# A change to a kernel

A Trainium2 kernel in raw Bass. Each change is traced through the code before it is run; then its result is given, and at the end why.

## The inputs

From the reference program:

~~~python
kernel_name = 'mk_decoder_preln_d2_seqx_r4_7f3829'
~~~

The reference program's inputs, by name, type and shape:

~~~text
x: float32 [2, 1024, 256]
ctx_1024: float32 [2, 77, 256]
mask_1x1xSxS2_ik0: int32 [1, 1, 1024, 77]
L0_attn_Wq: float32 [256, 256]
L0_attn_bq: float32 [256]
L0_attn_Wk: float32 [256, 256]
L0_attn_bk: float32 [256]
L0_attn_Wv: float32 [256, 256]
L0_attn_bv: float32 [256]
L0_attn_Wo: float32 [256, 256]
L0_attn_bo: float32 [256]
L0_xattn_fm_w: float32 [16, 16]
L0_xattn_fm_b: float32 [16]
L0_xattn_fc_w: float32 [256, 512]
L0_xattn_fc_b: float32 [256]
L0_ffn_signatures_raw: float32 [64, 256]
L0_ffn_knot_values: float32 [8]
L0_ffn_temperature: float32 [1]
L0_ffn_compress_w1: float32 [256, 64]
L0_ffn_compress_b1: float32 [64]
L0_ffn_compress_w2: float32 [64, 2]
L0_ffn_compress_b2: float32 [2]
L0_ffn_spline_w1: float32 [64, 2, 16]
L0_ffn_spline_b1: float32 [64, 16]
L0_ffn_spline_w2: float32 [64, 16, 1]
L0_ffn_spline_b2: float32 [64, 1]
L0_ffn_directions: float32 [64, 256]
L0_ffn_norm_gamma: float32 [256]
L0_ffn_norm_beta: float32 [256]
L0_ffn_output_scale: float32 [1]
L1_attn_w_attn: float32 [256, 768]
L1_attn_b_attn: float32 [768]
L1_attn_w_proj: float32 [256, 256]
L1_attn_b_proj: float32 [256]
L1_xattn_wq: float32 [256, 256]
L1_xattn_bq: float32 [256]
L1_xattn_wk: float32 [256, 256]
L1_xattn_bk: float32 [256]
L1_xattn_wv: float32 [256, 256]
L1_xattn_bv: float32 [256]
L1_xattn_wo: float32 [256, 256]
L1_xattn_bo: float32 [256]
L1_ffn_gate_w: float32 [16, 256]
L1_ffn_Wg: float32 [16, 256, 128]
L1_ffn_Wu: float32 [16, 256, 128]
L1_ffn_Wd: float32 [16, 128, 256]
L1_ffn_sg: float32 [256, 128]
L1_ffn_su: float32 [256, 128]
L1_ffn_sd: float32 [128, 256]
~~~

## The kernel

This version passes the check below. Parts that the changes do not touch are left out, as marked.

~~~python
from contextlib import ExitStack
import numpy as np
import concourse.bass as bass
from concourse import mybir
BATCH, SEQ, D = 2, 1024, 256
CTX = 77
HEADS, HD = 16, 16
P = 128
TILES = SEQ // P
DC = D // P
GROUPS = 4
HPG = HEADS // GROUPS
STRIP = 32
HALF_HEADS = P // HD
SPAN = 512
SPANS = SEQ // SPAN
TPS = SPAN // P
PARTS = 3
KSTACK = 6 * HD
EXPERTS, TOPK, INNER = 16, 4, 128
# ... lines 21 to 39 left out
DIVIDE_LAG = 2
TURN_LAG = {"b": 4, "e": 5}
SUMS_LAG = 4
UNIT_TILES = 2
UNIT_STEPS = 3
DISPATCH_START, COMBINE_START, COMBINE_LAG = 13, 12, 2
# ... lines 46 to 58 stand in the diff
AX = mybir.AxisListType
Q_PARTS = (0, 1, 2, 0, 1, 0)
K_PARTS = (0, 0, 0, 1, 1, 2)
CONSTS = {}
_at = 0
for _name, _width in (("ident", P), ("causal01", P), ("headmask", HALF_HEADS), ("sign", 1), ("iota8", 8), ("iota16", EXPERTS),
                      ("tile_ids", ROUTED_UNITS * UNIT_TILES), ("tile_ends", TILES), ("rows_out", TILES * TOPK), ("before", EXPERTS * EXPERTS),
# ... lines 66 to 70 left out
def constants():
    c = np.zeros((P, CONST_COLS), np.float32)
    def put(name, value):
        at, width = CONSTS[name]
# ... lines 75 to 93 left out
        self.sem, self.value = sem, 0
# ... lines 95 to 101 left out
        self.sem, self.value = sem, 0
# ... lines 103 to 107 left out
class Turns:
# ... lines 109 to 113 left out
        for _ in range(n):
# ... lines 115 to 119 left out
    def bank(self, k):
        return self.psum[:, self.places[k][0], :]
    def vacant(self, k):
        i, before, _ = self.places[k]
        return self.emptied[i], before
    def fills(self, k):
        return self.filled[self.places[k][0]], 1
    def full(self, k):
        i, _, before = self.places[k]
        return self.filled[i], before + 1
    def empties(self, k):
        return self.emptied[self.places[k][0]], 1
    def empty(self, k):
        i, before, _ = self.places[k]
        return self.emptied[i], before + 1
def pause(steps):
    for _ in range(steps):
        yield
def drain(stage):
    for _ in stage:
# ... lines 140 to 144 left out
    for n, _ in enumerate(main):
# ... lines 146 to 152 left out
def build(nc, A, out):
    with ExitStack() as ctx:
        def sb(name, shape, dt=F32):
            return ctx.enter_context(nc.sbuf_tensor(name, shape, dt))
        def sem(name):
            return ctx.enter_context(nc.semaphore(name))
        def carve(region, at, n, dt=F32):
            view = region[:, at:at + n]
            return view if dt is F32 else view.bitcast(dt)
# ... lines 162 to 164 left out
        HT = [sb(f"HT{b}", [P, DC, SEQ]) for b in range(BATCH)]
        stack_area = sb("stack_area", [P, 8192])
        area = [sb(f"area{b}", [P, 9728]) for b in range(BATCH)]
        work = [sb(f"work{i}", [P, SPAN]) for i in range(8)]
        W1 = sb("W1", [P, 2048])
# ... lines 170 to 192 left out
        def const(name):
            at, width = CONSTS[name]
# ... lines 195 to 197 left out
        ident = const("ident")
# ... lines 199 to 219 left out
        STACK_ORDER = [("a", b, g) for b in range(BATCH) for g in range(GROUPS)] + [("d", b, g) for b in range(BATCH) for g in range(GROUPS)]
# ... lines 221 to 242 left out
        wgu = [carve(area[c], 3792, EXPERTS * D) for c in range(DC)]
        wgu_shared = [carve(area[c], 7888, D) for c in range(DC)]
# ... lines 245 to 249 left out
        def routing_memory(b):
            m, at = Routing(), [TILES * ROW]
# ... lines 252 to 264 left out
            m.slot_tile = take(TILES * TOPK, I32)
            m.slot_f, m.row_f = take(TILES * TOPK), take(ROUTED_UNITS * UNIT_TILES)
            m.tiles, m.first, m.end = [take(EXPERTS) for _ in range(3)]
            m.expert = take(ROUTED_UNITS * UNIT_TILES)
            m.offset = take(ROUTED_UNITS * UNIT_TILES, I32)
            m.out_row = take(ROUTED_UNITS * UNIT_TILES, I32)
            m.is_k = take(TILES * TOPK * EXPERTS).rearrange("p (t k e) -> p t k e", t=TILES, k=TOPK)
            m.of_k = H[b][:, 4:6, :].rearrange("p a d -> p (a d)").rearrange("p (t k e) -> p t k e", t=TILES, k=TOPK)
            m.wide = H[b][:, 0:3, :].rearrange("p a d -> p (a d)")
            return m
        routing = [routing_memory(b) for b in range(BATCH)]
        rows_dram = [nc.dram_tensor(f"rows_by_slot{b}", (SLOTS, ROW), F32, kind="Internal").ap() for b in range(BATCH)]
# ... lines 277 to 291 stand in the diff
            m, at = Spline(), [0]
            def take(n):
                at[0] += n
                return carve(area[b], at[0] - n, n)
            m.S = take(TILES * GATE_COLS).rearrange("p (t n) -> p t n", t=TILES)
            m.cs, m.ts, m.zc = m.S[:, :, 0:CLUSTERS], m.S[:, :, CLUSTERS:CLUSTERS + TILES_FFN], m.S[:, :, CLUSTERS + TILES_FFN:]
            v8 = [take(TILES * 8).rearrange("p (t n) -> p t n", t=TILES) for _ in range(8)]
# ... lines 299 to 336 left out
        rows_set, maxima_done, weighted_done = sem("rows_set"), sem("maxima_done"), sem("weighted_done")
        values_zeroed = sem("values_zeroed")
        earlier_set, ones_bf_set, chosen_done, slots_done, experts_done = [sem(n) for n in ("earlier_set", "ones_bf_set", "chosen_done", "slots_done", "experts_done")]
        unused_stored = Landing(sem("unused_stored"))
        dispatched = [Landing(sem(f"dispatched{b}")) for b in range(BATCH)]
        unit_landed = [Landing(sem(f"unit{n}_landed")) for n in range(ROW_SLOTS)]
# ... lines 343 to 348 stand in the diff
        def turns(banks, n, signalled=None):
            return Turns(psum, filled, emptied, counts, banks, n, signalled)
        MAIN_T, MAIN_S, SIDE = (0, 1), (2, 3), (6, 7)
        u_ln, u_feat, u_state, u_scores, u_heads, u_out, u_features, u_ctx, u_ctx_turn, u_ctx_sum, u_ctx_out = ({} for _ in range(11))
        u_gates, u_onehot, u_qk, u_v, u_keys, u_route = ({} for _ in range(6))
        for b, t, s, o in ((0, MAIN_T, MAIN_S, (5,)), (1, SIDE, SIDE, (6,))):
            u_ln["a", b], u_feat[b], u_state[b] = turns(t, 4), turns(s, 16), turns(o, 7)
        def plan_heads(b):
            u_scores["a", b] = turns(MAIN_S, 32)
            u_heads["a", b] = [turns((4 + c,), 2 * GROUPS, range(1, 2 * GROUPS, 2)) for c in range(SPANS)]
# ... lines 359 to 411 left out
        UNITS = SHARED_UNITS + ROUTED_UNITS
        FIRST_ROUTED, FIRST_SHARED = (SHARED_UNITS, 0), (0, ROUTED_UNITS)
        def is_routed(b, n):
            return 0 <= n - FIRST_ROUTED[b] < ROUTED_UNITS
        def out_slot(b, routed):
            n = b * ROUTED_UNITS + routed
            return n % OUT_SLOTS, n // OUT_SLOTS
# ... lines 419 to 426 stand in the diff
        LN_AT = {phase: n for n, phase in enumerate("abcdef")}
        SIDE_WORK = (6, 7)
        def in_order(e):
            other = e["linear_inputs"](1)
            advance(e["linear_inputs"](0), other, INPUTS_LEAD)
# ... lines 432 to 463 left out
            for n, _ in enumerate(e["experts"](0)):
                next(other, None)
                next(other, None)
                if FIRST_ROUTED[0] + UNIT_STEPS <= n < DISPATCH_START:
# ... lines 468 to 470 left out
            for n, _ in enumerate(e["experts"](1)):
                next(results, None)
                if n % 2 == 0:
                    next(results, None)
                if n >= COMBINE_START:
                    next(other, None)
# ... lines 477 to 482 stand in the diff
                    t, c = 2 * pair + q // 2, q % 2
                    done = pe.transpose(u.bank(k)[:, q * P:(q + 1) * P], src[:, t, c * P:(c + 1) * P], ident)
                done.then_inc(*u.fills(k))
            def normalise(b, phase):
                u = u_ln[phase, b]
# ... lines 488 to 490 left out
                for pair in range(TILES // 2):
                    pe.wait_ge(ln_h[b], TILES * LN_AT[phase] + 2 * pair + 2)
                    pe.wait_ge(*u.vacant(pair))
                    turn_pair(u, pair, routing[b].rows if phase == "f" else H[b], pair)
                    yield
            def linear_inputs(b):
# ... lines 497 to 499 left out
                for k in range(2 * DC * SPANS):
# ... lines 501 to 503 left out
                    pe.wait_ge(*feat.vacant(2 * k))
# ... lines 505 to 507 left out
                    done.then_inc(*feat.fills(2 * k))
# ... lines 509 to 511 left out
                    pe.wait_ge(*feat.vacant(2 * k + 1))
                    for c in range(DC):
                        done = pe.matmul(feat.bank(2 * k + 1), HT[b][:, c, t * P:(t + 1) * P], w_attn0[:, c, D:3 * D], start=c == 0, stop=c == DC - 1)
                    done.then_inc(*feat.fills(2 * k + 1))
# ... lines 516 to 519 left out
                for c in range(TILES - 1):
                    pe.wait_ge(tok_done[b], c + 1)
                    pe.wait_ge(*state.vacant(c))
# ... lines 523 to 526 left out
                    done.then_inc(*state.fills(c))
                    yield from pause(2)
            def head_turn(b, u, k, o):
                pe.wait_ge(*u.vacant(k))
                for t in range(TPS):
                    done = pe.transpose(u.bank(k)[:, t * P:(t + 1) * P], o[:, t * P:(t + 1) * P], ident)
                done.then_inc(*u.fills(k))
            def linear_heads(b):
                score, heads, state = u_scores["a", b], u_heads["a", b], u_state[b]
                for g in range(GROUPS):
                    slot = slot_of["a", b, g]
                    stack = stacks[slot]
                    for n in range(TILES + HEADS_LAG):
                        if n < TILES:
# ... lines 541 to 543 left out
                            pe.wait_ge(*score.vacant(k))
# ... lines 545 to 547 left out
                            done.then_inc(*score.fills(k))
                        if n >= HEADS_LAG:
# ... lines 550 to 552 left out
                            if q == 0:
                                pe.wait_ge(*heads[c].vacant(2 * g))
# ... lines 555 to 571 left out
            def project(b, u, first, chunks, weight, ready):
                for pair in range(TILES // 2):
                    k = first + pair
                    ready(pair)
                    pe.wait_ge(*u.vacant(k))
# ... lines 577 to 611 left out
            def feature_inputs(b):
# ... lines 613 to 625 left out
                for g in range(GROUPS):
                    done = pe.matmul(u.bank(v)[0:CTX, g * P:(g + 1) * P], ctx_t[:, b, g // 2, :], fmbd[:, g % 2, :], start=g == 0, stop=True,
                                     skip_group_check=True)
                done.then_inc(*u.fills(v))
                pe.wait_ge(*u.vacant(k))
                for g in range(GROUPS):
                    done = pe.matmul(u.bank(k)[:, g * CTX:(g + 1) * CTX], fmbd[:, g % 2, :], ctx_t[:, b, g // 2, :], start=g == 0, stop=True,
                                     skip_group_check=True)
                done.then_inc(*u.fills(k))
                yield from pause(3)
            def context(b, phase):
                masked, at = phase == "e", BATCH * (phase == "e") + b
# ... lines 638 to 652 left out
                for n in range(len(items) + sums_lag):
# ... lines 654 to 671 left out
                    if n >= sums_lag and (n - sums_lag) % TPS == TPS - 1:
                        i = n - sums_lag
                        c, g, _ = items[i]
# ... lines 675 to 741 left out
            def maxima():
                u = u_max
                pe.wait_ge(masks_cast, 3)
                for n in range(len(GROUP_ORDER) + 1):
                    for i, (j, t, half) in enumerate(MAX_BLOCKS):
                        if n < len(GROUP_ORDER):
                            k, slot = max_turn(n, i), slot_of[("d", *GROUP_ORDER[n])]
                            stack, cols = stacks[slot], min(t + 1 - half * TPS, TPS) * P
# ... lines 750 to 754 left out
                            if half == t // TPS:
                                done = pe.matmul(u.bank(k)[:, cols - P:cols], ident_bf[:, :], mask_qk_bf[:, :], start=False, stop=True,
                                                 skip_group_check=True)
# ... lines 758 to 767 left out
            def weighted():
                def values(count):
# ... lines 770 to 773 left out
                    if kb == 0:
                        pe.wait_ge(*heads.vacant(0))
# ... lines 776 to 785 left out
                for count in range(blocks + 4):
# ... lines 787 to 797 left out
                    for j in range(HPG):
                        if count < blocks:
                            k, cols = HPG * block + j, SPAN - off
                            pe.wait_ge(*u.vacant(k))
# ... lines 802 to 805 left out
                            done.then_inc(*u.fills(k))
# ... lines 807 to 817 left out
            def masked_inputs(b):
# ... lines 819 to 821 left out
                for k in range(DC * SPANS):
# ... lines 823 to 825 left out
                    pe.wait_ge(*u.vacant(k))
                    for c in range(DC):
                        done = pe.matmul(u.bank(k), w_x[:, c, m * P:(m + 1) * P], HT[b][:, c, n * SPAN:(n + 1) * SPAN], start=c == 0, stop=c == DC - 1)
                    done.then_inc(*u.fills(k))
                    yield
                for m in range(DC):
                    k = 4 + m
                    pe.wait_ge(*u.vacant(k))
                    for c in range(DC):
                        done = pe.matmul(u.bank(k)[:, 0:CTX], w_x[:, c, D + m * P:D + (m + 1) * P], ctx_t[:, b, c, :], start=c == 0, stop=c == DC - 1)
                    done.then_inc(*u.fills(k))
                pe.wait_ge(*u.vacant(6))
                for c in range(DC):
                    done = pe.matmul(u.bank(6)[0:CTX, 0:D], ctx_t[:, b, c, :], w_x[:, c, 2 * D:3 * D], start=c == 0, stop=c == DC - 1)
                done.then_inc(*u.fills(6))
            def route(b):
# ... lines 842 to 844 left out
                pe.wait_ge(*u.vacant(0))
# ... lines 846 to 851 left out
                done.then_inc(*u.fills(0))
# ... lines 853 to 857 left out
                pe.wait_ge(*u.vacant(1))
                pe.matmul(bank[:, 0:P], earlier_bf, m.chosen.rearrange("p t e -> p (t e)"), start=True, stop=False, skip_group_check=True)
                for t in range(TILES - 1):
                    later = TILES - 1 - t
                    pe.matmul(bank[:, (t + 1) * EXPERTS:P].rearrange("p (n e) -> p n e", e=EXPERTS), ones_bf,
                              m.chosen[:, t, :].unsqueeze(1).to_broadcast([P, later, EXPERTS]), start=False, stop=t == TILES - 2, skip_group_check=True)
                for t in range(TILES):
                    done = pe.matmul(bank[:, P:P + EXPERTS], ones_bf, m.chosen[:, t, :], start=False, stop=t == TILES - 1, skip_group_check=True)
                done.then_inc(*u.fills(1))
# ... lines 867 to 879 stand in the diff
                        pe.wait_ge(unit_landed[slot].sem, 16 * use)
                        pe.wait_ge(*u_x.vacant(routed))
                        for q in range(UNIT_TILES):
                            for c in range(DC):
                                done = pe.transpose(u_x.bank(routed)[:, (q * DC + c) * P:(q * DC + c + 1) * P],
                                                    unit_rows[slot][:, q, c * P:(c + 1) * P], ident)
                        done.then_inc(*u_x.fills(routed))
# ... lines 887 to 920 stand in the diff
            def results(b):
                yield from pause(ROUTED_UNITS)
            def combine(b):
                yield from pause(TILES + COMBINE_LAG)
            in_order(dict(linear_inputs=linear_inputs, linear_heads=linear_heads, attention_out=attention_out, feature_inputs=feature_inputs,
                          context=context, context_out=context_out, spline=spline_layer, attention_inputs=attention_inputs, maxima=maxima,
                          weighted=weighted, masked_inputs=masked_inputs, route=route, experts=experts, results=results, combine=combine,
                          between=lambda where: None))
        def scalar_engine(act):
            def turn_copy(u, k, b, pair):
                act.wait_ge(*u.full(k))
                act.copy(HT[b][:, :, pair * 2 * P:(pair + 1) * 2 * P].rearrange("p c (t n) -> p t c n", t=2),
                         u.bank(k).rearrange("p (t c n) -> p t c n", t=2, c=DC)).then_inc(*u.empties(k))
# ... lines 934 to 938 left out
            def split(b, k, sets, before):
                _, rest, both, _ = sets
                act.copy(both[:, 0, :], before).then_inc(hi_done[b], 1)
                act.wait_ge(rest_done[b], k + 1)
                act.copy(both[:, 1, :], rest).then_inc(mid_done[b], 1)
            def feature(b, k):
                return qfeats[b][:, k // SPANS, k % SPANS * SPAN:(k % SPANS + 1) * SPAN] if k < 4 else linear_sets[b][k % 2][1]
            def split_feature(b, k):
                low, f, both, _ = linear_sets[b][k % 2]
# ... lines 948 to 955 left out
            def linear_inputs(b):
                yield from normalise(b, "a")
                feat = u_feat[b]
                act.wait_ge(*landed["cols"].all())
# ... lines 960 to 974 left out
            def head_copy(u, k, o, summed):
                act.wait_ge(*summed)
                act.copy(o[:, :], u.bank(k)).then_inc(*u.empties(k))
# ... lines 978 to 994 left out
            def feature_inputs(b):
# ... lines 996 to 999 left out
                for k in range(GROUPS * SPANS):
# ... lines 1001 to 1003 left out
                    act.activation(qx[b][:, g, n * SPAN:(n + 1) * SPAN], u.bank(k), ACT.Exp, bias=bias_col[:, 16:17],
                                   scale=const("sign")).then_inc(*u.empties(k))
# ... lines 1006 to 1013 left out
                done.then_inc(*u.empties(k))
                yield
                act.wait_ge(value_signed, b + 1)
                act.activation(vx["b", b][0:CTX, :, :].rearrange("p h e -> p (h e)"), work[0][0:CTX, :], ACT.Exp).then_inc(value_done, 1)
                yield
            def context(b, phase):
                masked, at = phase == "e", BATCH * (phase == "e") + b
# ... lines 1021 to 1028 left out
                for n in range(len(items) + sums_lag):
# ... lines 1030 to 1043 left out
                    if n >= sums_lag and (n - sums_lag) % TPS == TPS - 1:
                        c, g, _ = items[n - sums_lag]
                        group = c * GROUPS + g
                        if not masked or g % 2 == 1:
                            k, slot = (group // 2, g // 2) if masked else (group, g)
                            act.wait_ge(ctx_summed, 8 * at + group + 1)
                            act.copy(ox[b][slot][:, c * SPAN:(c + 1) * SPAN], sums.bank(k)).then_inc(*sums.empties(k))
                    yield
            def spline_layer(b):
                yield from normalise(b, "c")
                u, m = u_gates[b], spline[b]
                for t in range(TILES):
                    act.wait_ge(*u.full(t))
                    act.copy(m.S[:, t, :], u.bank(t)[:, 0:GATE_COLS]).then_inc(*u.empties(t))
# ... lines 1058 to 1073 left out
                for pair in range(TILES // TPS):
                    k = pair * (TPS + 1)
                    act.wait_ge(*u.full(k))
                    act.copy(work[SIDE_WORK[pair]][0:TILES_FFN, :], u.bank(k)[0:TILES_FFN, :]).then_inc(*u.empties(k))
                    yield
                    for q in range(TPS):
# ... lines 1080 to 1082 left out
                        act.copy(m.dirs[:, t, :], u.bank(k + 1 + q)[:, TABLE:TABLE + D]).then_inc(*u.empties(k + 1 + q))
# ... lines 1084 to 1090 left out
            def attention_inputs(b):
                yield from normalise(b, "d")
                u = u_qk[b]
                for k in range(2 * DC * SPANS):
                    yield
                    f, _, both, _ = softmax_sets[b][k % 2]
# ... lines 1097 to 1104 left out
            def weighted():
                blocks = len(GROUP_ORDER) * len(KEY_BLOCKS)
                for count in range(blocks + 4):
                    n, block = count // len(KEY_BLOCKS), count % len(KEY_BLOCKS)
                    for j in range(HPG):
                        if count < blocks:
                            (b, g), (c, kb) = GROUP_ORDER[n], KEY_BLOCKS[block]
                            u, k, cols = u_scores["d", b, g], HPG * block + j, SPAN - max(0, kb * P - c * SPAN)
# ... lines 1113 to 1116 left out
                            act.activation(p[:, 0:cols], u.bank(k)[:, 0:cols], ACT.Exp).then_inc(*u.empties(k))
# ... lines 1118 to 1130 left out
            def route(b):
# ... lines 1132 to 1134 left out
                act.activation(routing[b].sc.rearrange("p t e -> p (t e)"), u.bank(0)[:, 0:P], ACT.Exp, scale=-1.0).then_inc(*u.empties(0))
                yield from pause(ROUTE_STEPS + TILES * TOPK)
            def experts(b):
                u_x, u_g, u_d = u_rows[b], u_gu[b], u_down[b]
                for n in range(UNITS + UNIT_STEPS):
                    x, g, d = n, n - 1, n - 3
                    if is_routed(b, x):
                        routed = x - FIRST_ROUTED[b]
                        act.wait_ge(*u_x.full(routed))
                        if routed >= 2:
                            act.wait_ge(*u_g.full(x - 2))
# ... lines 1146 to 1155 stand in the diff
                        act.wait_ge(*u_d.full(d))
# ... lines 1157 to 1162 stand in the diff
            def combine(b):
                yield from pause(TILES + COMBINE_LAG)
            def between(where):
                if where == "softmax":
                    for c in range(SPANS):
                        act.wait_ge(*u_ctx_sum["b", 1].empty(6 + c))
                    for s in (1, 0, 2):
                        if s == 0:
                            act.wait_ge(x_splined[0], TILES)
                        act.copy(stacks[s]["k"][KSTACK:KSTACK + 2, :, :].rearrange("p j t -> p (j t)"),
                                 const("sign")[KSTACK:KSTACK + 2, :].to_broadcast([2, HPG * SEQ])).then_inc(rows_set, 1)
            act.wait_ge(*landed["consts"].all())
            for o, n in ((ident_bf, "ident"), (mask_qk_bf, "mask_qk"), (mask_kq_bf, "mask_kq")):
                act.copy(o[:, :], const(n)).then_inc(masks_cast, 1)
# ... lines 1177 to 1180 left out
        def vector_engine(dve):
            steps = dve_steps
            def normalise(b, phase):
# ... lines 1184 to 1193 left out
                for pair in range(TILES // 2):
                    dve.wait_ge(ln_scale[b], 2 * s + pair // 2 + 1)
                    for t in (2 * pair, 2 * pair + 1):
                        dve.tensor_scalar(routing[b].rows[:, t, 0:D] if phase == "f" else H[b][:, t, :], X[:, base + t, :], mv[b][:, t, 0:1],
                                          rstd[b][:, 1, t:t + 1], ALU.subtract, ALU.mult).then_inc(ln_h[b], 1)
# ... lines 1199 to 1220 left out
            def linear_inputs(b):
                yield from normalise(b, "a")
                feat, state = u_feat[b], u_state[b]
                weights = chain(mask_weights(), ffn_weights()) if b == 0 else pause(0)
                dve.wait_ge(*landed["cols"].all())
                dve.wait_ge(*landed["row0"].all())
                for k in range(2 * DC * SPANS):
# ... lines 1228 to 1232 left out
                    dve.tensor_scalar(f, feat.bank(2 * k), bias_col[:, 2 * w + m:2 * w + m + 1], 0.0, ALU.add, ALU.max).then_inc(*feat.empties(2 * k))
# ... lines 1234 to 1246 left out
                    dve.tensor_tensor(vaug[b][:, t, :, 0:HD], token[:, D:2 * D].rearrange("p (h e) -> p h e", h=HEADS),
                                      bias_row[:, 1, :].rearrange("p (h e) -> p h e", h=HEADS), ALU.add).then_inc(*feat.empties(2 * k + 1))
# ... lines 1249 to 1253 left out
                drain(weights)
# ... lines 1255 to 1299 left out
            def residual(b, u, k, pair, biased):
                t0 = b * TILES + 2 * pair
# ... lines 1302 to 1333 left out
            def context(b, phase):
                masked, at = phase == "e", BATCH * (phase == "e") + b
# ... lines 1336 to 1551 left out
            def attention_inputs(b):
                yield from normalise(b, "d")
                u = u_qk[b]
                for k in range(2 * DC * SPANS):
                    yield
                    w, m = k // DC % 2, k % DC
                    f, _, both, _ = softmax_sets[b][k % 2]
# ... lines 1559 to 1577 left out
            def maxima():
                u = u_max
                for n in range(len(GROUP_ORDER) + 1):
                    for i, (j, t, half) in enumerate(MAX_BLOCKS):
                        if n < len(GROUP_ORDER):
                            k, cols = max_turn(n, i), min(t + 1 - half * TPS, TPS) * P
# ... lines 1584 to 1610 left out
            def masked_inputs(b):
# ... lines 1612 to 1619 left out
                for m in range(DC):
# ... lines 1621 to 1624 left out
                    done.then_inc(*u.empties(4 + m))
# ... lines 1626 to 1632 left out
                done.then_inc(*u.empties(6))
            def route(b):
# ... lines 1635 to 1653 left out
                dve.tensor_copy(chosen_k, m.index[:, :, 0:TOPK]).then_inc(*steps.up())
# ... lines 1655 to 1665 left out
                dve.tensor_reduce(col, m.best[:, :, 0:TOPK], AX.X, ALU.add).then_inc(*steps.up())
# ... lines 1667 to 1670 left out
                dve.tensor_tensor(m.comb_k.rearrange("p (t k) -> p t k", t=TILES), m.best[:, :, 0:TOPK],
                                  col.unsqueeze(2).to_broadcast([P, TILES, TOPK]), ALU.mult).then_inc(*steps.up())
# ... lines 1673 to 1683 left out
                dve.tensor_tensor(by_expert, before, m.tiles.unsqueeze(1).to_broadcast([P, EXPERTS, EXPERTS]), ALU.mult).then_inc(*steps.up())
                dve.wait_ge(*steps.now())
                dve.tensor_reduce(m.first, by_expert, AX.X, ALU.add).then_inc(*steps.up())
                yield
                dve.wait_ge(*steps.now())
                dve.tensor_tensor(m.end, m.first, m.tiles, ALU.add).then_inc(*steps.up())
                dve.scalar_tensor_tensor(m.slot, m.first.unsqueeze(1).to_broadcast([P, TILES, EXPERTS]), float(P),
                                         u.bank(1)[:, 0:P].rearrange("p (t e) -> p t e", t=TILES), ALU.mult, ALU.add).then_inc(*u.empties(1))
                dve.wait_ge(*u.empty(1))
                dve.tensor_tensor(m.of_k, m.is_k, m.slot.unsqueeze(2).to_broadcast(wide), ALU.mult).then_inc(*steps.up())
# ... lines 1694 to 1702 left out
                dve.scalar_tensor_tensor(m.slot_k, m.slot_k, float(ROUTED_UNITS * UNIT_TILES), m.slot_tile, ALU.mult, ALU.add).then_inc(slots_done, 1)
# ... lines 1704 to 1711 left out
                dve.wait_ge(*steps.now())
                dve.tensor_scalar(m.expert, m.expert, float(EXPERTS - 1), None, ALU.min).then_inc(*steps.up())
                routed_steps[b] = steps.now()
                dve.wait_ge(*steps.now())
                dve.tensor_scalar(m.offset, m.expert, float(D), None, ALU.mult).then_inc(experts_done, 1)
                yield from pause(TILES * TOPK - OFFSETS_LAG)
# ... lines 1718 to 1735 stand in the diff
                        dve.tensor_tensor(X[:, t0:t0 + UNIT_TILES, :], X[:, t0:t0 + UNIT_TILES, :],
                                          u_d.bank(d).rearrange("p (s d) -> p s d", s=UNIT_TILES), ALU.add).then_inc(*u_d.empties(d))
                    if is_routed(b, x):
                        routed = x - FIRST_ROUTED[b]
                        slot, use = routed % ROW_SLOTS, b * (ROUTED_UNITS // ROW_SLOTS) + routed // ROW_SLOTS + 1
                        tiles, mine = slice(UNIT_TILES * routed, UNIT_TILES * (routed + 1)), of_expert[routed % 2]
                        dve.wait_ge(unit_landed[slot].sem, 16 * use)
                        dve.wait_ge(*routed_steps[b])
                        dve.tensor_tensor(mine, unit_rows[slot][:, :, D:D + TOPK], m.expert[:, tiles].unsqueeze(2).to_broadcast([P, UNIT_TILES, TOPK]),
                                          ALU.is_equal).then_inc(*steps.up())
                        dve.wait_ge(*steps.now())
                        dve.tensor_tensor(mine, mine, unit_rows[slot][:, :, D + TOPK:ROW], ALU.mult).then_inc(*steps.up())
                        dve.wait_ge(*steps.now())
# ... lines 1749 to 1754 stand in the diff
            def combine(b):
                slots = RETURN_SLOTS[b]
                for t in range(TILES):
                    if t == 0:
                        yield from pause(COMBINE_LAG)
                    earlier = TILES // RETURN_SLOTS[0] if b and t < RETURN_SLOTS[0] else 0
                    dve.wait_ge(returned_landed[t % slots].sem, 16 * (earlier + t // slots + 1))
                    for k in range(TOPK):
                        done = dve.scalar_tensor_tensor(X[:, b * TILES + t, :], returned_rows[b][t % slots][:, k, :],
                                                        routing[b].comb_k[:, t * TOPK + k:t * TOPK + k + 1], X[:, b * TILES + t, :], ALU.mult, ALU.add)
                        if k < TOPK - 1:
                            done.then_inc(*steps.up())
                            dve.wait_ge(*steps.now())
                    done.then_inc(x_final[b], 1)
                    yield
            def between(where):
                if where == "masked":
                    for c in range(SPANS):
                        dve.wait_ge(*u_heads["d"][BATCH - 1, GROUPS - 1, c].empty(1))
                    dve.tensor_tensor(earlier_bf, const("causal01"), ident, ALU.subtract).then_inc(earlier_set, 1)
# ... lines 1775 to 1778 left out
        def gpsimd_engine(pool):
# ... lines 1780 to 1802 left out
            def half_root(b, phase, half):
                pool.wait_ge(ln_stats[b], 2 * LN_AT[phase] + half + 1)
                inverse_root(b, slice(half * TPS, (half + 1) * TPS)).then_inc(ln_scale[b], 1)
# ... lines 1806 to 1812 left out
            def lowest_feature(b, k):
                low, _, both, last = linear_sets[b][k % 2]
# ... lines 1815 to 1840 left out
            def context(b, phase):
                at, count = BATCH * (phase == "e") + b, SPANS * GROUPS * TPS
                for n in range(count + TURN_LAG[phase] + SUMS_LAG):
                    i = n - DIVIDE_LAG
                    if 0 <= i < count and not ((phase, b) == ("e", 1) and i in VECTOR_DIVIDES):
                        of_i = 32 + 8 * (i % 8)
                        ex3 = work[i % 6][:, 0:HPG * CTX].rearrange("p (j k) -> p j k", j=HPG)
                        pool.wait_ge(ctx_inverse, count * at + i + 1)
                        if (phase, b) == ("e", 1) and i == VECTOR_DIVIDES.stop:
                            pool.wait_ge(ctx_prob, count * at + i)
                        pool.tensor_tensor(ex3, ex3, small[:, of_i + 4:of_i + 8].unsqueeze(2).to_broadcast([P, HPG, CTX]),
                                           ALU.mult).then_inc(ctx_prob, 1)
# ... lines 1853 to 1872 left out
            def attention_inputs(b):
                yield from normalise(b, "d", 1, "row2")
                ones_column(b)
                for k in range(2 * DC * SPANS):
                    yield
                    f, _, both, last = softmax_sets[b][k % 2]
# ... lines 1879 to 1893 left out
            def route(b):
# ... lines 1895 to 1899 left out
                for t in range(TILES):
                    for k in range(TOPK):
                        at = t * TOPK + k
# ... lines 1903 to 1907 left out
            def results(b):
                m = routing[b]
                for routed in range(ROUTED_UNITS):
                    slot, _ = out_slot(b, routed)
# ... lines 1912 to 1933 left out
        def sync_engine(sp):
# ... lines 1935 to 1938 left out
            def store_parts(phase, b, name, m, n, count, parts):
                _, _, both, last = parts
# ... lines 1941 to 1946 left out
            def load_stacks(phase, b, g):
                at, slot = STACK_ORDER.index((phase, b, g)), slot_of[phase, b, g]
# ... lines 1949 to 1961 left out
                earlier = [key for key in STACK_ORDER[:at] if slot_of[key] == slot]
# ... lines 1963 to 2028 left out
            def experts(b):
                for n in range(UNITS + UNIT_STEPS):
                    if is_routed(b, n):
                        routed = n - FIRST_ROUTED[b]
# ... lines 2033 to 2045 left out
            def combine(b):
                by_token = outs_dram[b].rearrange("(t p k) d -> t p k d", p=P, k=TOPK)
                slots = RETURN_SLOTS[b]
# ... lines 2049 to 2136 left out
def lay_out(I):
# ... lines 2138 to 2157 left out
    cols = [f["L0_attn_bq"], f["L0_attn_bk"], np.tile(f["L0_xattn_fm_b"], P // HD), np.zeros(3 * P, np.float32),
# ... lines 2159 to 2181 left out
~~~

## The check

Each version is built for the chip and then run in the instruction-level simulator with its race detector on. The run must end, and the outputs must be finite and agree with the reference within bounds. A version can fail by a data race, a semaphore race, a deadlock, NaN or inf, wrong values, a read of memory that it has not written, or a refusal by the build. The simulator fills memory that was never written with NaN and refuses most reads of bytes that still belong to an earlier tile.

## Change 1, to the kernel above

~~~diff
--- before.py
+++ after.py
@@ -46,13 +46,13 @@
 ROUTE_STEPS, POSITIONS_AT, OFFSETS_LAG = 11, 7, 3
 ROUTE_LEAD = 8
 VECTOR_DIVIDES = range(6, 26)
-RETURN_SLOTS = (4, 8)
+RETURN_SLOTS = (4, 6)
 ROUTED_UNITS = 24
 SLOTS = ROUTED_UNITS * UNIT_TILES * P
 SHARED_UNITS = TILES // UNIT_TILES
 ROW = D + 2 * TOPK
 NOBODY, NOWHERE = 1e3, 2.0 ** 20
-ROW_SLOTS, OUT_SLOTS = 3, 11
+ROW_SLOTS, OUT_SLOTS, HIDDEN_SLOTS = 3, 11, 4
 F32, BF16, I32 = mybir.dt.float32, mybir.dt.bfloat16, mybir.dt.int32
 ALU = mybir.AluOpType
 ACT = mybir.ActivationFunctionType
@@ -277,15 +277,14 @@
         outs_dram = [nc.dram_tensor(f"outs_by_token{b}", (SEQ * TOPK, D), F32, kind="Internal").ap() for b in range(BATCH)]
         unit_rows = [W2[:, n * UNIT_TILES * ROW:(n + 1) * UNIT_TILES * ROW].rearrange("p (s n) -> p s n", s=UNIT_TILES) for n in range(ROW_SLOTS)]
         rows_t = [work[n][:, :].rearrange("p (s c n) -> p s c n", s=UNIT_TILES, c=DC) for n in range(2)]
-        hidden = [work[2][:, n * D:(n + 1) * D].rearrange("p (s i) -> p s i", s=UNIT_TILES) for n in range(2)]
-        hidden_t = [work[3][:, n * D:(n + 1) * D].rearrange("p (s n) -> p s n", s=UNIT_TILES) for n in range(2)]
+        hidden_t = [work[2 + n // 2][:, n % 2 * D:(n % 2 + 1) * D].rearrange("p (s n) -> p s n", s=UNIT_TILES) for n in range(HIDDEN_SLOTS)]
         unit_out = [work[4 + n][:, :] for n in range(3)] + [stack_area[:, n * SPAN:(n + 1) * SPAN] for n in range(OUT_SLOTS - 3)]
         of_expert = [work[7][:, n * UNIT_TILES * TOPK:(n + 1) * UNIT_TILES * TOPK].rearrange("p (s k) -> p s k", s=UNIT_TILES) for n in range(2)]
         of_h = [[H[b][:, n * TOPK:(n + 1) * TOPK, :] for n in range(2)] for b in range(BATCH)]
         of_ht = [HT[0][:, c, :].rearrange("p (k d) -> p k d", k=TOPK) for c in range(DC)]
         of_rows = [[carve(area[b], n * TOPK * D, TOPK * D).rearrange("p (k d) -> p k d", k=TOPK) for n in range(2)] for b in range(BATCH)]
-        of_w = [carve(W1, n * TOPK * D, TOPK * D).rearrange("p (k d) -> p k d", k=TOPK) for n in range(2)]
-        returned_rows = [of_h[0] + of_rows[0], of_h[1] + of_rows[1] + of_ht + of_w]
+        unit_w = [W1[:, n * 1024:(n + 1) * 1024].rearrange("p (s c n) -> p s c n", s=UNIT_TILES, c=DC) for n in range(2)]
+        returned_rows = [of_h[0] + of_rows[0], of_h[1] + of_rows[1] + of_ht]
         class Spline:
             pass
         def spline_memory(b):
@@ -343,6 +342,7 @@
         out_landed = [Landing(sem(f"out{n}_landed")) for n in range(OUT_SLOTS)]
         returned_landed = [Landing(sem(f"returned{n}_landed")) for n in range(RETURN_SLOTS[1])]
         out_rows_done, silu_done = sem("out_rows_done"), sem("silu_done")
+        weights_set = [sem(f"weights{c}_set") for c in range(DC)]
         x_final = per_batch("x_final")
         dve_steps, act_steps, pool_steps = Steps(sem("dve_steps")), Steps(sem("act_steps")), Steps(sem("pool_steps"))
         counts = [[0, 0] for _ in range(8)]
@@ -419,8 +419,7 @@
         def results_in(slot, b):
             return len(range(slot, (b + 1) * ROUTED_UNITS, OUT_SLOTS))
         u_rows = [turns((0, 1), ROUTED_UNITS) for _ in range(BATCH)]
-        u_gu = [turns((2, 3), UNITS) for _ in range(BATCH)]
-        u_hidden = [turns((4,), UNITS) for _ in range(BATCH)]
+        u_gu = [turns((2, 3, 4), UNITS) for _ in range(BATCH)]
         u_down = [turns((5, 6), UNITS) for _ in range(BATCH)]
         def stats_steps(phase):
             return FIRST_STATS if phase in "ad" else 0
@@ -477,6 +476,21 @@
             drain(results)
             drain(other)
             drain(e["combine"](1))
+        def copy_weights(engine, copy, b, x, c):
+            routed, m = x - FIRST_ROUTED[b], routing[b]
+            first = UNIT_TILES * routed
+            if routed == 0:
+                engine.wait_ge(experts_done, b + 1)
+                if b == 0:
+                    engine.wait_ge(*u_ctx_out["e", 1].full(TILES // 2 - 1))
+            if routed >= 2:
+                engine.wait_ge(*u_gu[b].full(x - 2))
+            elif b:
+                engine.wait_ge(*u_gu[0].full(FIRST_ROUTED[0] + ROUTED_UNITS - 2 + routed))
+            for q in range(UNIT_TILES):
+                at = engine.value_load(m.offset[0:1, first + q:first + q + 1], min_val=0, max_val=(EXPERTS - 1) * D)
+                done = copy(unit_w[routed % 2][:, q, c, :], wgu[c][:, bass.ds(at, D)])
+            done.then_inc(weights_set[c], 1)
         def tensor_engine(pe):
             def turn_pair(u, k, src, pair):
                 for q in range(4):
@@ -867,13 +881,13 @@
                 yield from pause(ROUTE_STEPS - POSITIONS_AT + TILES * TOPK)
             def experts(b):
                 m = routing[b]
-                u_x, u_g, u_h, u_d = u_rows[b], u_gu[b], u_hidden[b], u_down[b]
+                u_x, u_g, u_d = u_rows[b], u_gu[b], u_down[b]
                 weights_at = {}
                 pe.wait_ge(*landed["moe"].all())
                 for pair in range(TILES // 2):
                     pe.wait_ge(*u_ln["f", b].empty(pair))
                 for n in range(UNITS + UNIT_STEPS):
-                    x, g, h, d = n, n - 1, n - 2, n - 3
+                    x, g, d = n, n - 1, n - 3
                     if is_routed(b, x):
                         routed = x - FIRST_ROUTED[b]
                         slot, use = routed % ROW_SLOTS, b * (ROUTED_UNITS // ROW_SLOTS) + routed // ROW_SLOTS + 1
@@ -887,34 +901,38 @@
                     if 0 <= g < UNITS:
                         if is_routed(b, g):
                             pe.wait_ge(*u_x.empty(g - FIRST_ROUTED[b]))
+                            for c in range(DC):
+                                pe.wait_ge(weights_set[c], b * ROUTED_UNITS + g - FIRST_ROUTED[b] + 1)
                         pe.wait_ge(*u_g.vacant(g))
-                        for q in range(UNIT_TILES):
-                            for c in range(DC):
-                                if is_routed(b, g):
-                                    lhs, w = rows_t[(g - FIRST_ROUTED[b]) % 2][:, q, c, :], wgu[c][:, bass.ds(weights_at[g][q], D)]
-                                else:
-                                    t = UNIT_TILES * (g - FIRST_SHARED[b]) + q
-                                    lhs, w = HT[b][:, c, t * P:(t + 1) * P], wgu_shared[c]
-                                done = pe.matmul(u_g.bank(g)[:, q * D:(q + 1) * D], lhs, w, start=q == 0 and c == 0, stop=c == DC - 1,
-                                                 skip_group_check=True)
+                        first = True
+                        if is_routed(b, g):
+                            for q in range(UNIT_TILES):
+                                for half in range(2):
+                                    cols = slice(half * D + q * P, half * D + (q + 1) * P)
+                                    for c in range(DC):
+                                        done = pe.matmul(u_g.bank(g)[:, cols], unit_w[(g - FIRST_ROUTED[b]) % 2][:, q, c, half * INNER:(half + 1) * INNER],
+                                                         rows_t[(g - FIRST_ROUTED[b]) % 2][:, q, c, :], start=first, stop=c == DC - 1,
+                                                         skip_group_check=True)
+                                        first = False
+                        else:
+                            t0 = UNIT_TILES * (g - FIRST_SHARED[b])
+                            for half in range(2):
+                                for c in range(DC):
+                                    done = pe.matmul(u_g.bank(g)[:, half * D:(half + 1) * D], wgu_shared[c][:, half * INNER:(half + 1) * INNER],
+                                                     HT[b][:, c, t0 * P:(t0 + UNIT_TILES) * P], start=first, stop=c == DC - 1, skip_group_check=True)
+                                    first = False
                         done.then_inc(*u_g.fills(g))
                     if is_routed(b, x):
                         pe.wait_ge(experts_done, b + 1)
                         first = UNIT_TILES * (x - FIRST_ROUTED[b])
                         weights_at[x] = [pe.value_load(m.offset[0:1, first + q:first + q + 1], min_val=0, max_val=(EXPERTS - 1) * D)
                                          for q in range(UNIT_TILES)]
-                    if 0 <= h < UNITS:
-                        pe.wait_ge(*u_g.empty(h))
-                        pe.wait_ge(*u_h.vacant(h))
-                        for q in range(UNIT_TILES):
-                            done = pe.transpose(u_h.bank(h)[:, q * P:(q + 1) * P], hidden[h % 2][:, q, :], ident)
-                        done.then_inc(*u_h.fills(h))
                     if 0 <= d < UNITS:
-                        pe.wait_ge(*u_h.empty(d))
+                        pe.wait_ge(*u_g.empty(d))
                         pe.wait_ge(*u_d.vacant(d))
                         for q in range(UNIT_TILES):
                             w = wd[:, bass.ds(weights_at[d][q], D)] if is_routed(b, d) else wd_shared
-                            done = pe.matmul(u_d.bank(d)[:, q * D:(q + 1) * D], hidden_t[d % 2][:, q, :], w, start=q == 0, stop=True,
+                            done = pe.matmul(u_d.bank(d)[:, q * D:(q + 1) * D], hidden_t[d % HIDDEN_SLOTS][:, q, :], w, start=q == 0, stop=True,
                                              skip_group_check=True)
                         done.then_inc(*u_d.fills(d))
                     yield
@@ -1146,10 +1164,9 @@
                         act.copy(rows_t[routed % 2].rearrange("p s c n -> p (s c n)"), u_x.bank(routed)).then_inc(*u_x.empties(routed))
                     if 0 <= g < UNITS:
                         act.wait_ge(*u_g.full(g))
-                        if g >= 2:
-                            act.wait_ge(*u_hidden[b].full(g - 2))
-                        act.activation(hidden[g % 2], u_g.bank(g).rearrange("p (s n) -> p s n", s=UNIT_TILES)[:, :, 0:INNER],
-                                       ACT.Silu).then_inc(silu_done, 1)
+                        if g >= HIDDEN_SLOTS:
+                            act.wait_ge(*u_d.full(g - HIDDEN_SLOTS))
+                        act.activation(hidden_t[g % HIDDEN_SLOTS].rearrange("p s n -> p (s n)"), u_g.bank(g)[:, 0:D], ACT.Silu).then_inc(silu_done, 1)
                     if is_routed(b, d):
                         routed = d - FIRST_ROUTED[b]
                         slot, use = out_slot(b, routed)
@@ -1157,6 +1174,8 @@
                         if use:
                             act.wait_ge(out_landed[slot].sem, 16 * UNIT_TILES * use)
                         act.copy(unit_out[slot], u_d.bank(d)).then_inc(*u_d.empties(d))
+                    if is_routed(b, x):
+                        copy_weights(act, act.copy, b, x, 0)
                     yield
             def results(b):
                 yield from pause(ROUTED_UNITS)
@@ -1718,18 +1737,13 @@
             routed_steps = {}
             def experts(b):
                 m = routing[b]
-                u_g, u_h, u_d = u_gu[b], u_hidden[b], u_down[b]
+                u_g, u_d = u_gu[b], u_down[b]
                 for n in range(UNITS + UNIT_STEPS):
-                    x, g, h, d = n, n - 1, n - 2, n - 3
+                    x, g, d = n, n - 1, n - 3
                     if 0 <= g < UNITS:
                         dve.wait_ge(silu_done, b * UNITS + g + 1)
-                        dve.tensor_tensor(hidden[g % 2], hidden[g % 2], u_g.bank(g).rearrange("p (s n) -> p s n", s=UNIT_TILES)[:, :, INNER:],
-                                          ALU.mult).then_inc(*u_g.empties(g))
-                    if 0 <= h < UNITS:
-                        dve.wait_ge(*u_h.full(h))
-                        if h >= 2:
-                            dve.wait_ge(*u_d.full(h - 2))
-                        dve.tensor_copy(hidden_t[h % 2].rearrange("p s n -> p (s n)"), u_h.bank(h)[:, 0:D]).then_inc(*u_h.empties(h))
+                        gated = hidden_t[g % HIDDEN_SLOTS].rearrange("p s n -> p (s n)")
+                        dve.tensor_tensor(gated, gated, u_g.bank(g)[:, D:2 * D], ALU.mult).then_inc(*u_g.empties(g))
                     if 0 <= d < UNITS and not is_routed(b, d):
                         t0 = b * TILES + UNIT_TILES * (d - FIRST_SHARED[b])
                         dve.wait_ge(*u_d.full(d))
@@ -1749,6 +1763,7 @@
                         dve.tensor_reduce(m.row_f[:, tiles], mine, AX.X, ALU.add).then_inc(*steps.up())
                         dve.wait_ge(*steps.now())
                         dve.tensor_scalar(m.out_row[:, tiles], m.row_f[:, tiles], NOWHERE, None, ALU.add).then_inc(out_rows_done, 1)
+                        copy_weights(dve, dve.tensor_copy, b, x, 1)
                     yield
             def results(b):
                 yield from pause(ROUTED_UNITS)
~~~

### Trace

Step 1. The hunks in order.
- Constants: `RETURN_SLOTS` goes from (4, 8) to (4, 6), and `HIDDEN_SLOTS` = 4 is new.
- Views: `hidden` is removed. `hidden_t` becomes four 256-column slots over work[2] and work[3]. `of_w` is removed, and `unit_w` takes all of W1 as two 1024-column slots. `returned_rows[1]` is now of_h[1] + of_rows[1] + of_ht.
- Semaphores: `weights_set`, one per chunk c. `returned_landed` shrinks with `RETURN_SLOTS[1]`.
- Turns: `u_gu` takes banks 2, 3, 4 and `u_hidden` is removed.
- New helper `copy_weights`, called by ACT for c = 0 and by DVE for c = 1.
- PE: routed gate/up products have weights stationary and rows moving, so the output is already transposed. The hidden transposes go.
- ACT: Silu writes `hidden_t` directly.
- DVE: multiplies in place in `hidden_t`. Its PSUM copy of the transpose goes.

Step 2. Orientation and shapes. `unit_w[..][:, q, c, half*128:(half+1)*128]` is 128 by 128 stationary and `rows_t[..][:, q, c, :]` is 128 by 128 moving. The output is [inner, token]. Columns are half*256 + q*128, so gate takes 0..255 and up takes 256..511, one 2 KiB bank. Shared units move 256 tokens per half into the same places. `first` is true only for the first matmul in the bank, which is the safe idiom the Trainium skill's PSUM page gives for several groups in one bank: the later groups find clear bits and overwrite. Silu reads 0:D and the multiply reads D:2D. The down product uses `hidden_t[d % HIDDEN_SLOTS][:, q, :]` as [inner, token] stationary, which is right. The DVE multiply has one PSUM input and one SBUF input, also legal.

Step 3. Is `hidden_t` reused safely? Unit g uses slot g % 4. For g = 4, ACT awaits `u_d[b].full(0)`, the PE's last read of slot 0. A middle unit, g = 13, awaits full(9). For b = 1, g = 0..3 has no wait, and slots 0..3 were last read by units 24..27 of batch 0. Those are routed, since FIRST_ROUTED[0] = 4, and ACT itself waited `u_d` full(d) before `act.copy(unit_out[slot], u_d.bank(d))`. ACT's own earlier waits close this one.

Step 4. Bank rotation. UNITS = 4 + 24 = 28. With three banks, unit 3 reuses bank 2 after `u_g.vacant(3)`, which needs the DVE multiply of unit 0. At PE step n = 4 that multiply belongs to DVE step 1, so no circle. Batch 1 starts again at bank 2; the turn objects carry counts per bank, and the places are recorded in creation order. `u_d` stays on 5 and 6, and `u_rows` on 0 and 1, so bank 4 has no other user among the expert turns.

Step 5. `unit_w` writers and readers. Routed unit r uses slot r % 2. At r = 2 of batch 0 (x = 6), the engine awaits `u_gu[0].full(4)`, unit r = 0, the previous reader. For b = 1, r = 0 awaits unit 4 + 24 - 2 = 26 of batch 0, which is r = 22, slot 0; r = 1 awaits unit 27, slot 1. PE awaits weights_set[c] >= b*24 + r + 1 for both c, matching one increment per unit from one engine each. Each increment sits on the second q copy, and both copies run in order on that engine's queue.

Step 6. Can the new waits form a circle? At step n, ACT and DVE end with the copy for x = n, awaiting full(n-2), which PE issues in step n-1. PE's step n-1 needs the weights of unit n-2, copied at the end of step n-2. Silu at step n awaits full(n-1) from PE step n, which needs copies made at step n-1. Everything points backwards. The first copy of batch 0 also awaits `u_ctx_out["e", 1].full(3)`; the place of that stage in `in_order` is left out, so nothing is claimed about it.

Step 7. `m.offset` read by ACT and DVE through `value_load`: experts_done >= b + 1 is awaited at r = 0, after DVE's own tensor_scalar wrote all offsets. The slices of `wgu[c]` run to at most 15*256 + 256 = 4096 columns, inside the region.

Step 8. Combine with six slots. The list for b = 1 has 2 + 2 + 2 = 6 entries, so indexing is in range. The wait is `dve.wait_ge(returned_landed[t % slots].sem, 16 * (earlier + t // slots + 1))` with `earlier = TILES // RETURN_SLOTS[0] if b and t < RETURN_SLOTS[0] else 0`. Does it count correctly once tiles wrap?
- b = 0, slots = 4: t = 0 awaits 16 on slot 0; t = 4 awaits 32 on slot 0. After batch 0, semaphores 0..3 have reached 32.
- b = 1, t = 0: earlier = 8 // 4 = 2, so 16 * 3 = 48 on slot 0. Right, and t = 1 likewise on slot 1.
- b = 1, t = 4, 5: slots 4 and 5, earlier 0, await 16. Right, those slots had no landing before.
- b = 1, t = 6: slot 0, `t < RETURN_SLOTS[0]` is 6 < 4, false, so earlier = 0. The wait is 16 * (0 + 1 + 1) = 32.
- b = 1, t = 7: slot 1, again 32.

Slot 0 has had landings for b0 t0, b0 t4 and b1 t0, so it stands at 48 before the fourth. The fourth, for t = 6, brings it to 64. A wait for 32 was already met in batch 0. With eight slots t never wrapped in batch 1, so the expression held; with six it does not.

Step 9. Does another line order the read? For t = 6 DVE runs `scalar_tensor_tensor(X[..], returned_rows[1][0][:, k, :], ...)` after only the vacuous wait and its own steps. Waits for t = 1..5 are on other semaphores. The Trainium skill's DMA page says that completion is not FIFO and only the full increment means data landed, so landings of t = 5 in slot 5 say nothing about t = 6. The issuing side of `combine` is left out; whatever it waits for before refilling slot 0, the DVE's read needs a wait on completion, and the DVE's line is printed whole. The read of of_h[1][0] is unordered with the DMA writing it, and of_h[1][1] likewise for t = 7.

Step 10. Weighing. The expert pipeline's rewrite holds on the printed lines. The fault is in the tail of combine(1): tiles 6 and 7 read slots 0 and 1 with waits 32 short. It is present on every schedule as an unordered pair, so the race detector should report it even if the data happened to land; wrong values would only come behind it. The forecast is a data race between the DMA into returned_rows[1][0] and DVE's read of it.

Verdict before the run: it fails with a data race (chance of passing: 4 in 100).

### Result

The version failed with a data race.

~~~text
RaceCondition: Single-core race (core 0)
READ(H1) without proper synchronization with prior op WRITE(H1) that updates returned0_landed to 64, but this READ only waited on returned0_landed >= 48. The prior op is SDMA packets on HWDGE queue of SP (qSPDynamicHW) engines 0,1,2,3,4,5,6,7,8,9,10,11,12,13,14,15 (#377 on engine 0).
Prior Instruction I-680 :  SP DMACopy wait:S[x_final1]>=1 out=[dt.float32@H1_set:[[2048, 128], [1, 1024]]] in=[dt.float32@outs_by_token1_set+786432:[[1024, 128], [1, 1024]]] queue=qSPDynamicHW mode=Copy oob_is_err=True cce_op=AluOpType.bypass single_packet=False ant_dge_precooked=True  update:S[returned0_landed]+=16
Current Instruction I-19983 : DVE TensorScalarPtr wait:S[returned0_landed]>=32 out=[dt.float32@X_set+3584:[[4096, 128], [1, 256]]] in=[dt.float32@H1_set:[[2048, 128], [1, 256]], dt.float32@area1_set+2720:[[9728, 128], [1, 1]], dt.float32@X_set+3584:[[4096, 128], [1, 256]]] op0=AluOpType.mult reverse0=False op1=AluOpType.add reverse1=False apply_transpose=False is_tensor_scalar_addr=False is_scalar_tensor_tensor=True is_tensor_tensor_scan=False negate_second_output=False  update:S[dve_steps]++1
~~~

## Trying a fix

Step 8 already found it: I-19983 is DVE's read for tile 6 of batch 1 (X_set+3584) with its wait for 32, while I-680 brings returned0_landed to 64; the 48 comes from tile 0. `earlier` must test the slot, `t % slots`, which also mends tile 7.

~~~diff
--- before.py
+++ after.py
@@ -1773,5 +1773,5 @@
                     if t == 0:
                         yield from pause(COMBINE_LAG)
-                    earlier = TILES // RETURN_SLOTS[0] if b and t < RETURN_SLOTS[0] else 0
+                    earlier = TILES // RETURN_SLOTS[0] if b and t % slots < RETURN_SLOTS[0] else 0
                     dve.wait_ge(returned_landed[t % slots].sem, 16 * (earlier + t // slots + 1))
                     for k in range(TOPK):
~~~

Tiles 6 and 7 of batch 1 now wait for 16 * (2 + 1 + 1) = 64 on slots 0 and 1, exactly the fourth landing. Tiles 0 to 5 and all of batch 0 keep their counts. I-680 already waits for x_final1 >= 1, so the refill follows the read of tile 0 and no circle arises. What remains is a left-out line of the issuing side, or wrong values that the race hid. Chance of passing: 91 in 100.

The patched version passed the check.

The run confirms that the changed test closes the race for tiles 6 and 7, and that nothing the check can see was hidden behind it; the patched version was not run on a chip. The patch cures the fault: the two waits now count the landing they read, and every other wait keeps its value. It gives up no needed overlap and no part of the change. The printed lines show no other place to mend.

## Why change 1 failed

The deciding rule is the Trainium skill's DMA page: only the full increment means the data landed, so where nothing but the slot's semaphore orders the read, the wait must count every landing on that slot up to and including the one it reads. With eight slots, `t % slots` equalled t in batch 1, which protected the same line in the original kernel. On a chip DVE could read stale or half-landed rows and give wrong sums (not run).

The trace in hindsight. Step 8 decided it, and step 9 found no other line ordering the read; both hold. Step 6's remark on the place of `u_ctx_out["e", 1]` rested on a left-out line; the passing run of the patched version, which keeps that wait, settles it, and with it the reuse of `hidden_t` and `unit_w` and the bank rotation as far as the simulator checks. Step 9 left the refilling side open; the message shows that the refill of slot 0 waits for `x_final1`, so DVE's read of tile 0 is finished before it. The refill of slot 1 for tile 7 is not printed; only the passing run speaks for it.

To carry over. When a ring of DMA landing slots shrinks so that a batch now wraps, recompute each slot's cumulative semaphore count for the wrapped tiles, and check that any offset carried from an earlier batch is chosen by slot index, not tile index.
